# A change to a kernel

A Trainium2 kernel in raw Bass. Each change is traced through the code before it is run; then its result is given, and at the end why.

## The inputs

From the reference program:

~~~python
kernel_name = 'mk_prb_d1_jaxref_r8_c63ea5'
~~~

The reference program's inputs, by name, type and shape:

~~~text
L0_attn_x: float32 [4, 1024, 128]
L0_attn_W_attn: float32 [128, 384]
L0_attn_b_attn: float32 [384]
L0_attn_W_proj: float32 [128, 128]
L0_attn_b_proj: float32 [128]
L0_attn_score_gain: float32 []
L0_ffn_gate_w: float32 [128, 8]
L0_ffn_gate_b: float32 [8]
L0_ffn_w1: float32 [8, 128, 256]
L0_ffn_b1: float32 [8, 256]
L0_ffn_w2: float32 [8, 128, 256]
L0_ffn_b2: float32 [8, 256]
L0_ffn_wg: float32 [8, 256, 256]
L0_ffn_bg: float32 [8, 256]
L0_ffn_w3: float32 [8, 256, 128]
L0_ffn_b3: float32 [8, 128]
~~~

## The kernel

This version passes the check below. Parts that the changes do not touch are left out, as marked.

~~~python
from contextlib import ExitStack
import concourse.bass as bass
from concourse import mybir
F32 = mybir.dt.float32
BF16 = mybir.dt.bfloat16
I32 = mybir.dt.int32
ALU = mybir.AluOpType
ACT = mybir.ActivationFunctionType
AX = mybir.AxisListType.X
P = 128
LN_EPS = 1e-5
SMALL = 1e-6
HUGE = 1e30
TINY = 1e-37
HALF = 512
TERMS = ((0, 3, 0), (3, 5, 1), (5, 6, 2))
NK = 6
VW = 10
SUM_R, SUM_U = 8, 9
def wait(engine, semaphore, value):
    if isinstance(value, int) and value <= 0:
        return
    engine.wait_ge(semaphore, value)
def layer_kernel(nc, x, w_attn, b_attn, w_proj, b_proj, score_gain, gate_w, gate_b, w_expert, out):
    B, T, C = x.shape
    E, _, WW = w_expert.shape
    F = 2 * P
    H = 16
    D = C // H
    N = B * T
    NT = N // P
    TB = T // P
    assert C == P and D == 8 and F == 2 * P
    TOPK = 2
    R = 2 * P
# ... lines 36 to 40 left out
    NQ = B * H // 4
    CH = T // HALF
    STEPS = [(c, j) for c in range(CH) for j in range(TB) if P * j < HALF * (c + 1)]
    NS = len(STEPS)
    LOW = [max(0, P * j - HALF * c) for c, j in STEPS]
# ... lines 46 to 74 left out
    PIECE_AT, PIECE_COUNT = [[] for _ in range(ALL)], [{"V": 0, "A": 0}]
# ... lines 76 to 85 left out
    NU, AVLAG = 4, 2
    NXT, NWB, NYB = 6, 3, 4
# ... lines 88 to 97 left out
    NE = B - 1
# ... lines 99 to 104 left out
    for n in range(ALL):
        takers += [("piece", m) for m, _ in PIECE_AT[n]] + [("score", 4 * n + g) for g in range(2 if NARROW[n % NS] else 4)]
        for kind, i in FFN_AT[n]:
            takers += [("m1", i), ("m2", i)] if kind == "m" else [(kind, i)]
        takers += [("sums", b) for b in side(n, S_TURN)]
        takers += [("proj", CH * b + c) for c in range(CH) for b in side(n, S_PROJ + c)]
# ... lines 111 to 116 stand in the diff
            return ctx.enter_context(nc.sbuf_tensor(name, shape, dt))
        def sem(name):
# ... lines 119 to 125 stand in the diff
        r_d = dram("scales", [NE, H, TB, P])
# ... lines 127 to 132 stand in the diff
        by_tile = sb("same_expert_earlier_tile", [P, 2, NT + 1, E], BF16)
        causal = sb("causal", [P, P])
        usel = sb("usel", [P, VW])
# ... lines 136 to 138 left out
        iota_x = sb("iota_x", [P, NX + 1])
        wa = sb("wa", [P, 3 * C + E])
        wp = sb("wp", [P, C])
# ... lines 142 to 147 stand in the diff
        gain = sb("gain", [P, 1])
        gsign = sb("gsign", [P, 4])
        xn_row = sb("xn_row", [P, NT, XW])
        xn = xn_row[:, :, 0:C]
        xt_all = sb("xt_all", [P, 2 * NXT, XW])
        row_to = [sb(f"row_to{i}", [P, 4], I32) for i in range(2)]
        logit = sb("logit", [P, NT, E])
# ... lines 155 to 160 left out
        def late(name, shape, dt=F32):
            return weights.enter_context(nc.sbuf_tensor(name, shape, dt))
        wb = [late(f"wb{i}", [P, WW]) for i in range(NWB)]
        xT = [late(f"xT{i}", [P, 2, R]) for i in range(2)]
        x1 = [late(f"x1_{i}", [P, 2, R]) for i in range(2)]
        zT = [late(f"zT{i}", [P, 2, 2, R]) for i in range(2)]
        sT = [late(f"sT{i}", [P, 2, 2, R]) for i in range(2)]
# ... lines 168 to 177 stand in the diff
        parts = [weights.enter_context(nc.sbuf_tensor(f"parts{b}", [P, 2, 3, T], BF16)) for b in (0, 2)]
        parts.append(weights.enter_context(nc.sbuf_tensor("parts3", [P, 2, 3, T], BF16)))
        weights.close()
# ... lines 181 to 183 left out
        mrow, sums, fw = sb("mrow", [P, 1, H, TB]), sb("sums", [P, 2, P]), sb("fw", [P, 3, P])
        yT, scale = sb("yT", [P, T]), sb("scale", [P, T])
        sb("rest_of_early", [P, 6 * T + B * T - NT * C - 6 * P - 2 * T - pad])
# ... lines 187 to 205 stand in the diff
        s_ready, u_ready, w_done, w_mask = sem("scores_ready"), sem("u_ready"), sem("w_done"), sem("w_masked")
        r_ready = [sem(f"r_ready{i}") for i in range(NU)]
        used = sem("u_and_r_used")
        acc_ev = sem("acc_evacuated")
        y_out, s_out = [sem("y_stored0"), sem("y_stored1")], [sem("sums_stored0"), sem("sums_stored1")]
        p_ready, p_used = sem("piece_ready"), {"V": sem("piece_used_vec"), "A": sem("piece_used_act")}
        fx = [sem(f"ffn_x_in{i}") for i in range(NXT)]
        fy = [sem(f"ffn_y_out{i}") for i in range(2)]
        mm = {n: sem(f"ffn_{n}_done") for n in ("tx", "m1", "m2", "ga", "gb", "my")}
# ... lines 215 to 218 left out
        sc_out, sc_in = sem("scales_stored"), sem("scales_in")
        y_in, yn_ready, proj = [sem(f"y_in{b}") for b in range(B)], sem("yn_ready"), sem("proj")
        x_again, res_x, res_y = sem("x_in_again"), sem("x_and_bias"), sem("attention_added")
        res_p, res_v = sem("experts_added_pool"), sem("experts_added_vec")
        gathered = [sem(f"gathered{b}") for b in range(B)]
        res_out = sem("result_out")
        phase = ExitStack()
        def tmp(name, shape, dt=F32):
            return phase.enter_context(nc.sbuf_tensor(name, shape, dt))
# ... lines 228 to 233 stand in the diff
        rt.insert(4, None)
        m_b = tmp("m_b", [P, NT, E], BF16)
        n_b = tmp("n_b", [P, 2, P], BF16)
        eq = [tmp(f"eq{i}", [P, E, 8 >> i]) for i in range(4)]
        rs = tmp("rs", [P, 12, NT])
        rx = tmp("rx", [P, NX + 1, E])
        rxs = tmp("rxs", [P, NX + 1])
# ... lines 241 to 250 stand in the diff
        W = [tmp(f"W{i}", [P, 4, HALF]) for i in range(NU)]
        yq = [tmp(f"yq{i}", [P, CH, HALF]) for i in range(2)]
        yb = [tmp(f"yb{i}", [P, 4, C]) for i in range(2)]
        assert 2 * CH * HALF + NYB * 2 * C <= 3 * T
        if 3 * T - 2 * CH * HALF - NYB * 2 * C:
            tmp("rest_of_parts", [P, 3 * T - 2 * CH * HALF - NYB * 2 * C])
        junk = {e: [tmp(f"junk_{e}{i}", [P, HALF], BF16) for i in range(2)] for e in "VA"}
# ... lines 258 to 264 stand in the diff
        flat = [bk[:, :, :].rearrange("p a n -> p (a n)") for bk in bank]
        row = lambda v: v.rearrange("(a n) -> a n", a=1)
# ... lines 267 to 277 stand in the diff
        def score(n, g):
            w = HALF - LOW[n % NS]
            if not NARROW[n % NS]:
# ... lines 281 to 300 left out
        def piece_sums(engine, b, to):
            for e in "VA":
                wait(engine, p_used[e], PIECE_COUNT[NP * 4 * (b + 1)][e])
            wait(engine, ms_t, b)
            by_n = msum[:, :, :, :].rearrange("p (b q) g n -> p n b (q g)", b=B)
            bs = slice(b, b + 1)
            for n in range(TB):
                if n == TB - 1:
                    engine.memset(to[:, :, :, n], 0.0).then_inc(m_row, 1)
                elif TB - 1 + n < MCOLS:
# ... lines 311 to 335 stand in the diff
            for b in range(B):
                wait(sp, x_in[b % 2], b // 2 * 16)
                sp.dma_start(x_t[:, b * TB:(b + 1) * TB, :], x_v[:, b * TB:(b + 1) * TB, :]).then_inc(x_in[b % 2], 16)
            sp.wait_ge(c_pool, 13)
            xs_t = xs_d.rearrange("(i p m) c -> i p m c", p=P, m=2)
            for k in range(NYB):
                tiles = xs_t[k::NYB].rearrange("i p m c -> p i (m c)")
# ... lines 343 to 368 stand in the diff
                    sp.dma_start(s_q[q, k], yq[par][at::32, :, :].rearrange("g c n -> g (c n)")).then_inc(s_out[par], 16)
# ... lines 370 to 388 stand in the diff
                        te[0:1, i:i + 3], engines=[mybir.EngineType.SP],
                        min_val=0, max_val=E - 1, skip_runtime_bounds_check_because="te is a minimum with E - 1")[1]
                if i >= NWB:
# ... lines 392 to 399 left out
            T_AT = [max(SCATTERS // PER_STEP + 1, STEP_OF["tx", i // 2] - 4) for i in range(NX)]
            for n in range(ALL):
                q, at = divmod(n, NS)
# ... lines 403 to 409 stand in the diff
                    if T_AT[i] == n:
                        if i == 0:
# ... lines 412 to 415 left out
                for b in side(n, S_SUMS + 1):
                    for par in range(2):
                        sp.wait_ge(s_out[par], 64 * (b + 1) + par)
# ... lines 419 to 471 left out
        def _(pool):
# ... lines 473 to 497 left out
            pool.tensor_tensor(eq[0][:, :, :], of_e[:, :, 0:8], of_e[:, :, 8:16], ALU.add).then_inc(c_tile, 1)
            for k, w in enumerate((4, 2, 1)):
                pool.wait_ge(c_tile, k + 1)
                pool.tensor_tensor(eq[k + 1][:, :, 0:w], eq[k][:, :, 0:w], eq[k][:, :, w:2 * w], ALU.add).then_inc(c_tile, 1)
            pool.wait_ge(c_tile, 4)
            for k in range(2):
                pool.tensor_copy(by_tile[:, k, :, :], eq[3][:, :, 0].unsqueeze(1).to_broadcast([P, NT + 1, E])).then_inc(c_tile, 1)
            for k in range(2):
# ... lines 506 to 514 stand in the diff
                if t == 0:
                    wait(pool, xs_out, 16 * k * NT)
# ... lines 517 to 522 left out
            def x_and_bias(b):
                pool.wait_ge(x_again, 16)
                pool.wait_ge(w_late, 48)
                some = xr[:, b * TB:(b + 1) * TB, :]
# ... lines 527 to 549 left out
            for n in range(ALL):
# ... lines 551 to 566 left out
                for p in range(2):
                    if by_pool(n, p):
# ... lines 569 to 572 left out
                        some = slot[:, 2 * p:2 * p + 2, 0:w]
# ... lines 574 to 584 left out
        def _(act):
# ... lines 586 to 588 left out
            act.dma_start(bv[:, :], rows_of(row(b_attn[2 * C:3 * C]), C)).then_inc(w_in, 16)
            act.dma_start(wa[:, 3 * C:], gate_w).then_inc(w_in, 16)
            act.dma_start(bgate[:, :], rows_of(row(gate_b), E)).then_inc(w_late, 16)
            act.dma_start(wp[:, :], w_proj).then_inc(w_late, 16)
            act.dma_start(bp[:, :], rows_of(row(b_proj), C)).then_inc(w_late, 16)
            def root(k, tiles):
                act.wait_ge(ln_v, LN_VAR[k])
                act.activation(lnw[:, 1, tiles], lnw[:, 0, tiles], ACT.Sqrt).then_inc(ln_s, 1)
# ... lines 597 to 638 stand in the diff
            def evacuate(kind, k):
                if kind == "tx":
                    n = len(tiles_of(k))
                    act.wait_ge(mm["tx"], k + 1)
                    wait(act, mm["m2"], 2 * k - 2)
                    act.copy(xT[k % 2][:, 0:n, :].rearrange("p m t -> p (m t)"), bank_of("tx", k)[:, 0:n * R]).then_inc(ev["tx"], 1)
                if kind == "m":
                    act.wait_ge(mm["m1"], k + 1)
                    wait(act, ev["m2"], k - 1)
                    for h in range(2):
                        last = act.activation(x1[k % 2][:, h, :], bank_of("m1", k)[:, h * R:(h + 1) * R], ACT.Identity,
                                              bias=wb[k % NWB][:, IN_B1 + h:IN_B1 + h + 1])
                    last.then_inc(ev["m1"], 1)
                if kind in ("ga", "gb"):
                    h = int(kind == "gb")
                    act.wait_ge(mm[kind], k + 1)
                    wait(act, mm["my"], k - 1)
                    for i in tiles_of(k):
                        last = act.activation(sT[k % 2][:, h, i % 2, :], bank_of(kind, k)[:, i % 2 * R:(i % 2 + 1) * R], ACT.Silu,
                                              bias=wb[i % NWB][:, IN_BG + h:IN_BG + h + 1])
                    last.then_inc(ev[kind], 1)
            for n in range(ALL + AVLAG + 2):
                y = n - AVLAG - 1
                if y >= 0 and y % NS in ENDS:
# ... lines 663 to 669 stand in the diff
                    act.copy(yq[q % 2][:, STEPS[y % NS][0], :], acc).then_inc(acc_ev, 1)
                if n < ALL:
                    for m, e in PIECE_AT[n]:
                        if e == "A":
                            act.wait_ge(p_ready, m + 1)
                            k_th, at = PIECE_COUNT[m]["A"], 0
                            wait(act, p_used["A"], k_th - 1)
# ... lines 677 to 692 left out
                for p in range(2):
                    if 0 <= y < ALL and not by_pool(y, p):
# ... lines 695 to 698 left out
                        some = W[y % NU][:, 2 * p:2 * p + 2, 0:HALF - LOW[y % NS]]
                        act.activation(some, some, ACT.Square).then_inc(r_ready[y % NU], 1)
        @block.tensor
        def _(pe):
# ... lines 703 to 774 stand in the diff
                return last
            def ffn(kind, k):
                if kind == "m":
# ... lines 778 to 780 left out
                    for part, at in (("m1", IN_W1), ("m2", IN_W2)):
                        wait_bank(pe, part, k)
# ... lines 783 to 787 left out
                to = bank_of(kind, k)
# ... lines 789 to 794 left out
                for i in tiles_of(k):
                    w, at = wb[i % NWB], i % 2 * R
# ... lines 797 to 804 left out
                    if kind == "my":
                        for m in range(2):
                            cols = slice(at + m * C, at + (m + 1) * C)
                            for h in range(2):
                                last = pe.matmul(to[:, cols], sT[k % 2][:, h, i % 2, m * P:(m + 1) * P],
# ... lines 810 to 821 stand in the diff
                        for g, t, k, w, _ in PIECES[m % NP]:
                            last = pe.matmul(piece(m)[:, at:at + w], QS[par][in_rows[g % 2], g // 2, P * t:P * (t + 1)],
# ... lines 824 to 832 left out
                if n < ALL:
# ... lines 834 to 839 left out
                    for c in range(CH):
                        for b in side(n, S_PROJ + c):
                            pe.wait_ge(yn_ready, b + 1)
                            wait_bank(pe, "proj", CH * b + c)
                            for t in range(TB // CH):
                                at = (c * (TB // CH) + t) * P
# ... lines 846 to 880 left out
                last.then_inc(proj, 1)
        @block.vector
# ... lines 883 to 894 stand in the diff
            def following(instruction):
                in_order[0] += 1
                instruction.then_inc(ln_v, 1)
                vec.wait_ge(ln_v, in_order[0])
            def mean_and_var(b):
                vec.wait_ge(x_in[b % 2], 16 * (b // 2 + 1))
                for t in range(b * TB, (b + 1) * TB):
                    last = vec.bn_stats(st[:, t, :], x_t[:, t, :])
                following(last)
# ... lines 904 to 910 stand in the diff
                vec.wait_ge(ln_s, k + 1)
                following(vec.reciprocal(lnw[:, 2, tiles], lnw[:, 1, tiles]))
                following(vec.tensor_tensor(lnw[:, 3, tiles], lnw[:, 0, tiles], lnw[:, 2, tiles], ALU.mult))
# ... lines 914 to 942 stand in the diff
                instructions[-1].then_inc(route, 1)
                vec.wait_ge(route, steps[0])
# ... lines 945 to 951 stand in the diff
            chain(vec.tensor_reduce(rs[:, 1, :], rt[1][:, :, :], AX, ALU.min))
            chain(vec.tensor_tensor(rt[2][:, :, :], e_of, by_e(rs[:, 1, :]), ALU.is_equal))
# ... lines 954 to 958 left out
            chain(vec.tensor_tensor(rt[5][:, :, :], e_of, by_e(rs[:, 3, :]), ALU.is_equal),
                  vec.tensor_tensor(rs[:, 4, :], rs[:, 2, :], rs[:, 0, :], ALU.subtract))
# ... lines 961 to 969 stand in the diff
            a, k = 0, 1
            for b_ in (1, 2, 3):
# ... lines 972 to 982 left out
            chain(*[vec.tensor_tensor(to, rt[3][:, :, :], chosen[:, :, :], ALU.mult)
                    for to, chosen in ((rt[0][:, :, :], rt[2]), (rt[1][:, :, :], rt[5]))])
# ... lines 985 to 1006 stand in the diff
            vec.tensor_tensor(gsign[:, 3:4], gsign[:, 2:3], gsign[:, 2:3], ALU.mult).then_inc(s_gain, 1)
            vec.wait_ge(s_gain, 5)
            def evacuate(kind, k):
                if kind == "m":
                    vec.wait_ge(mm["m2"], k + 1)
                    vec.wait_ge(ev["m1"], k + 1)
                    wait(vec, mm["gb"], k // 2 - 1)
# ... lines 1014 to 1017 left out
                if kind == "my":
                    vec.wait_ge(mm["my"], k + 1)
                    wait(vec, fy[k % 2], 64 * (k // 2))
                    for i in tiles_of(k):
                        at = slice(i % 2 * 2, i % 2 * 2 + 2)
# ... lines 1023 to 1044 left out
            for n in range(ALL):
                for m, e in PIECE_AT[n]:
                    if e == "V":
                        vec.wait_ge(p_ready, m + 1)
                        k_th, at = PIECE_COUNT[m]["V"], 0
# ... lines 1050 to 1072 left out
                for c in range(CH):
                    for b in side(n, S_PROJ + c):
                        vec.wait_ge(proj, CH * b + c + 1)
                        vec.wait_ge(res_x, b + 1)
                        some = xr[:, b * TB + c * TB // CH:b * TB + (c + 1) * TB // CH, :]
# ... lines 1078 to 1094 left out
            for c in range(CH):
                vec.wait_ge(proj, CH * NE + c + 1)
                some = xr[:, NE * TB + c * TB // CH:NE * TB + (c + 1) * TB // CH, :]
# ... lines 1098 to 1100 left out
def expert_rows(np, w1, b1, w2, b2, wg, bg, w3, b3):
    E, C, F = w1.shape
# ... lines 1103 to 1105 left out
def kernel(**inputs):
# ... lines 1107 to 1112 left out
    for name, a in [(n, inputs[n]) for n in _INS] + [("experts", expert_rows(np, *of_ffn))]:
# ... lines 1114 to 1117 left out
        args.append(nc.dram_tensor("in_" + name, a.shape, mybir.dt.from_np(a.dtype), kind="ExternalInput").ap())
    shape = np.asarray(inputs["L0_attn_x"]).shape
    args.append(nc.dram_tensor("out", shape, F32, kind="ExternalOutput").ap())
# ... lines 1121 to 1123 left out
~~~

## The check

Each version is built for the chip and then run in the instruction-level simulator with its race detector on. The run must end, and the outputs must be finite and agree with the reference within bounds. A version can fail by a data race, a semaphore race, a deadlock, NaN or inf, wrong values, a read of memory that it has not written, or a refusal by the build. The simulator fills memory that was never written with NaN and refuses most reads of bytes that still belong to an earlier tile. The race detector takes semaphore waits and drains, with what follows from them, as order. Queue order serves between TensorE's matmuls and transposes, except in the row-tile case below; on another engine it does not order a compute instruction's write after an earlier compute instruction's read, whatever the distance. It also counts as data races, when nothing orders them, two engines on one PSUM bank and 32-partition quadrant, reads included; two matmuls from different row tiles of one tiling mode into one bank and quadrant; and two Pool instructions in which different Q7 cores both read or both write the same 16 partitions, the cores being counted from each operand's start partition. A wait on an engine's compute instruction covers its earlier compute instructions. Most reads of SBUF or PSUM bytes last written under another tensor's name are refused, padding included.

## Change 1, to the kernel above

~~~diff
--- before.py
+++ after.py
@@ -111,6 +111,14 @@
     PLACE = {who: k for k, who in enumerate(takers)}
     B_POOL = 2
     ROUTE_M, ROUTE_PLACES, ROUTE_STEPS = 12, 24, 27
+    QUAD_LOADS = 2 * (1 + 3 + 2 * 2 + 2) + 1
+    CASTS = [(0, 1, 0), (0, 0, 0), (0, 1, 1), (0, 0, 1), (0, 1, 2), (0, 0, 2), (1, 1, 0), (1, 0, 0), (1, 1, 1), (1, 0, 1),
+             (1, 1, 2), (1, 0, 2)] + [(b, k, p) for b in (2, 3) for p in range(3) for k in (1, 0)]
+    LESS = [who for who in CASTS if who[2] < 2]
+    cast_of = lambda b, k, p: CASTS.index((b, k, p)) + 1
+    less_of = lambda b, k, p: LESS.index((b, k, p)) + 1
+    KQ_AT = {(0, 1): 0, (0, 0): 1, (1, 1): 0, (1, 0): 1, (2, 1): 3, (2, 0): 0, (3, 1): 1, (3, 0): 3}
+    KQ_PRIOR = {(1, 1): (0, 1), (1, 0): (0, 0), (2, 0): (1, 1), (3, 1): (1, 0), (3, 0): (2, 1)}
     ctx = ExitStack()
     with ctx:
         def sb(name, shape, dt=F32):
@@ -119,7 +127,7 @@
             return ctx.enter_context(nc.semaphore(name))
         def dram(name, shape, dt=F32):
             return nc.dram_tensor(name, shape, dt, kind="Internal").ap()
-        qk_d = dram("qk_stacked", [2, B * P, NK, T], BF16)
+        qk_d = dram("qk_parts", [2, B * P, 3, T], BF16)
         v_d = dram("v_stationary", [NQ, P, TB, 4 * VW])
         y_d = dram("attention_of_v", [B * H, D, T])
         s_d = dram("sums_of_r_and_u", [2, B * H, T])
@@ -127,6 +135,8 @@
         xs_d = dram("sorted_x", [NX * R, XW])
         ys_d = dram("weighted_y", [N * TOPK + NYB * R, C])
         ident = sb("ident", [P, P])
+        minus = [sb(f"minus_{n}", [P, P], BF16) for n in "qk"]
+        gneg = sb("gneg", [P, 1])
         ones = sb("ones", [P, P])
         tri = sb("earlier", [P, P], BF16)
         ones_b = sb("ones_b", [P, P], BF16)
@@ -142,6 +152,7 @@
         bq = sb("bq", [P, 1])
         bq_s = sb("bq_s", [P, 1])
         bv = sb("bv", [P, C])
+        wv, bv_q = sb("wv", [P, C + E]), sb("bv_q", [P, C])
         sel = sb("sel", [P, TB, C])
         bgate = sb("bgate", [P, E])
         bp = sb("bp", [P, C])
@@ -168,10 +179,9 @@
         weights.close()
         xr = xn
         x_t = weights.enter_context(nc.sbuf_tensor("x_t", [P, NT, C], F32))
-        qkf = x_t[:, :, :].rearrange("p n c -> p (n c)").rearrange("p (a s t) -> p a s t", a=2, s=2)
         early = weights.enter_context(ExitStack())
         early.enter_context(nc.sbuf_tensor("before_vb", [P, 3 * T], F32))
-        vb = [early.enter_context(nc.sbuf_tensor(f"vb{i}", [P, 4, TB, 4, VW], F32)) for i in range(2)]
+        vb = [early.enter_context(nc.sbuf_tensor(f"vb{i}", [P, 4, TB, VW, 4], F32)) for i in range(2)]
         early.enter_context(nc.sbuf_tensor("behind_vb", [P, 3 * T - 2 * 4 * TB * 4 * VW], F32))
         xnT_all = early.enter_context(nc.sbuf_tensor("xnT_all", [P, B, T], F32))
         early.close()
@@ -187,19 +197,18 @@
         xt = [xt_all[:, 2 * i:2 * i + 2, :] for i in range(NXT)]
         bank = [ctx.enter_context(nc.psum_tensor(f"bank{i}", [P, 2, HALF], F32)) for i in range(4)]
         c_pool, c_vec, c_tile = sem("constants_pool"), sem("constants_vec"), sem("tile_constants")
+        wv_set = sem("v_weights_set")
         w_in, w_ffn = sem("small_weights_in"), [sem(f"expert_in{i}") for i in range(NWB)]
         x_in, w_late = [sem("x_in0"), sem("x_in1")], sem("late_weights_in")
-        xn_ready = sem("xn_ready")
+        xn_ready = [sem(f"xn_ready{b}") for b in range(B)]
         s_gain = sem("gain_sign")
         ln_v, ln_s = sem("ln_vector"), sem("ln_sqrt")
         tr_done, xnT_ready = sem("xn_transposed"), sem("xnT_ready")
         q_mm, k_mm, v_mm = sem("q_mm"), sem("k_mm"), sem("v_mm")
-        qk_f = sem("qk_float_ready")
         v_ev, lg_ev, k_mean, m_mm = sem("v_evacuated"), sem("logits_evacuated"), sem("k_mean"), sem("k_mean_mm")
-        part_a, part_b = sem("part_rounded"), sem("second_part_rounded_vec")
-        part_v, part_p = [[sem(f"{n}_{e}") for e in ("pool", "vec")] for n in ("part_rest", "last_part_rounded")]
+        minus_set, part_cast, part_less = sem("minus_set"), sem("part_rounded"), sem("part_taken_off")
         part_out = [sem(f"parts_stored{b}") for b in range(B)]
-        v_out = [sem("v_stored0"), sem("v_stored1")]
+        v_out = [sem(f"v_stored{b}") for b in range(B)]
         route, r_mm, r_exp = sem("route"), sem("route_mm"), sem("route_exp")
         z_out, row_end, xs_out = sem("xs_emptied"), sem("row_ends"), sem("xs_scattered")
         qk_in = [sem("quad_in0"), sem("quad_in1")]
@@ -228,6 +237,7 @@
         st = tmp("st", [P, NT, 6])
         mv = tmp("mv", [P, NT, 2])
         lnw = tmp("lnw", [P, 5, NT])
+        shift = tmp("shift", [P, NT])
         ksum = tmp("ksum", [P, B])
         k_off = tmp("k_off", [P, B])
         rt = [tmp(f"rt{i}", [P, NT, E]) for i in range(6) if i != 4]
@@ -241,10 +251,8 @@
         rc = tmp("rc", [P, E, NLIM])
         rce = tmp("rce", [P, 4, E])
         phase.close()
-        phase.enter_context(nc.sbuf_tensor("before_rest", [P, NU * 4 * HALF - 2 * T], F32))
-        qk0 = tmp("qk0", [P, 2, T])
-        rest = [tmp(f"rest{i}", [P, 2, T]) for i in range(2)]
-        tmp("before_parts1", [P, NU * 4 * HALF - 4 * T])
+        phase.enter_context(nc.sbuf_tensor("before_vb2", [P, 2 * NU * 4 * HALF - 2 * 4 * TB * 4 * VW], F32))
+        vb += [tmp(f"vb{i}", [P, 4, TB, VW, 4]) for i in (2, 3)]
         parts.insert(1, tmp("parts1", [P, 2, 3, T], BF16))
         phase.close()
         U = [tmp(f"U{i}", [P, 4, HALF]) for i in range(NU)]
@@ -258,7 +266,7 @@
         QS = [tmp(f"QS{i}", [P, 2, T], BF16) for i in range(2)]
         KS = [tmp(f"KS{i}", [P, 2, T], BF16) for i in range(2)]
         in_rows = [slice(64 * r, 64 * r + NK * D) for r in range(2)]
-        VS = [tmp(f"VS{i}", [P, TB, 4, VW]) for i in range(2)]
+        VS = [tmp(f"VS{i}", [P, TB, VW, 4]) for i in range(2)]
         phase.close()
         x_v = x.rearrange("b (t p) c -> p (b t) c", p=P)
         out_v = out.rearrange("b (t p) c -> p (b t) c", p=P)
@@ -267,11 +275,11 @@
         s_q = s_d.rearrange("k (q g) t -> q k g t", g=4)
         VG = C + E
         in_bank = HALF // VG
-        v_banks = lambda par: [(t, min(in_bank, TB - t), (bank[par][:, 0, :], bank[par][:, 1, :], bank[2][:, par, :])[t // in_bank])
-                               for t in range(0, TB, in_bank)]
+        V_CHUNKS = [(b, t, min(in_bank, TB - t)) for b in range(B) for t in range(0, TB, in_bank)]
+        v_bank = lambda k: bank[2][:, k % 2, :]
         v_tiles = lambda at, n: at[:, 0:n * VG].rearrange("p (t c) -> p t c", c=VG)
-        v_bias = bv[:, :].unsqueeze(1).to_broadcast([P, TB, C])
-        qk_q = qk_d.rearrange("s (q hh r d) k t -> s q r (d k) hh t", hh=2, r=2, d=D)
+        v_bias = bv_q[:, :].unsqueeze(1).to_broadcast([P, TB, C])
+        qk_q = qk_d.rearrange("s (q hh r d) k t -> s q r d k hh t", hh=2, r=2, d=D)
         def rows_of(ap, n):
             return ap.to_broadcast([P, n])
         bank_of = lambda *who: bank[PLACE[who] % NBANK // 2][:, PLACE[who] % NBANK % 2, :]
@@ -311,25 +319,8 @@
                     engine.tensor_tensor(to[:, :, :, n], by_n[:, n, bs, :], by_n[:, TB - 1 + n, bs, :], ALU.add).then_inc(m_row, 1)
                 else:
                     engine.tensor_copy(to[:, :, :, n], by_n[:, n, bs, :]).then_inc(m_row, 1)
-        rounds = [(0, 0), (0, 1), (1, 0), (2, 0), (1, 1), (3, 0), (2, 1)]
-        rounded = lambda b, n, s: 2 * rounds.index((b, n)) + 2 - s
-        B_PARTS = 3
-        by_vec = lambda b: int(b >= B_PARTS)
-        taken = lambda b, s: 2 * (b - B_PARTS * by_vec(b)) + 2 - s
-        qk_at = lambda b, s: qk0[:, s, :] if b == 0 else qkf[:, b % 2, s, :]
-        LN_VAR = (3, 15)
-        def take_off(engine, b, s, n):
-            e, par = by_vec(b), b % 2
-            if n == 0:
-                engine.wait_ge(part_a, rounded(b, 0, s))
-                if b >= 2:
-                    engine.wait_ge(part_p[0], taken(b - 2, s))
-                engine.tensor_tensor(rest[par][:, s, :], qk_at(b, s), parts[b][:, s, 0, :], ALU.subtract).then_inc(part_v[e], 1)
-            else:
-                engine.wait_ge(*((part_b, taken(b, s)) if e else (part_a, rounded(b, 1, s))))
-                engine.wait_ge(part_v[e], taken(b, s))
-                engine.tensor_tensor(parts[b][:, s, 2, :], rest[par][:, s, :], parts[b][:, s, 1, :],
-                                     ALU.subtract).then_inc(part_p[e], 1)
+        LN_VAR = (3, 11, 22)
+        LN_SCALE, LN_SHIFT = (8, 16, 27), 17
         block = ctx.enter_context(nc.Block())
         @block.sync
         def _(sp):
@@ -343,26 +334,27 @@
                 sp.dma_start(tiles, xt[k].rearrange("p m c -> p (m c)").unsqueeze(1).to_broadcast([P, tiles.shape[1], 2 * XW]),
                              ).then_inc(z_out, 16)
             def store_v(b):
-                sp.wait_ge(v_ev, b + 1)
-                for hq in range(4):
-                    sp.dma_start(v_d[b * 4 + hq].rearrange("p t n -> p (t n)"),
-                                 vb[b % 2][:, hq].rearrange("p t g n -> p (t g n)")).then_inc(v_out[b % 2], 16)
+                sp.wait_ge(c_vec, 2 + 2 * B + 1)
+                sp.wait_ge(v_ev, (b + 1) * len(V_CHUNKS) // B)
+                sp.dma_start(v_d[b * 4:(b + 1) * 4].rearrange("q p t n -> p q (t n)"),
+                             vb[b][:, :, :, :, :].rearrange("p q t n g -> p q (t n g)")).then_inc(v_out[b], 16)
             def store_parts(b):
-                of_b = parts[b]
-                for n in range(3):
-                    for s in (1, 0):
-                        if n == 2:
-                            sp.wait_ge(part_p[by_vec(b)], taken(b, s))
-                        else:
-                            sp.wait_ge(*((part_b, taken(b, s)) if n and by_vec(b) else (part_a, rounded(b, n, s))))
-                        k, to, part = TERMS[2 - n if s else n]
-                        some = of_b[:, 1, 0:to - k, :] if s else of_b[:, 0, part:part + 1, :].to_broadcast([P, to - k, T])
-                        sp.dma_start(qk_d[s, b * P:(b + 1) * P, k:to, :], some).then_inc(part_out[b], 16)
-            def load_quad(q, par):
-                for r in range(2):
-                    sp.dma_start(QS[par][in_rows[r], :, :], qk_q[0, q, r]).then_inc(qk_in[par], 16)
-                    sp.dma_start(KS[par][in_rows[r], :, :], qk_q[1, q, r]).then_inc(qk_in[par], 16)
-                sp.dma_start(VS[par][:, :, :, :].rearrange("p t g n -> p t (g n)"), v_d[q]).then_inc(qk_in[par], 16)
+                for s in (1, 0):
+                    sp.wait_ge(part_cast, cast_of(b, s, 2))
+                    sp.dma_start(qk_d[s, b * P:(b + 1) * P, :, :], parts[b][:, s, :, :]).then_inc(part_out[b], 16)
+            def load_rows(q, par, r):
+                at = 64 * r
+                for k, to, part in TERMS:
+                    n = to - k
+                    if n == 3:
+                        sp.dma_start(KS[par][at:at + n * D, :, :], qk_q[1, q, r].rearrange("d k hh t -> (d k) hh t")).then_inc(qk_in[par], 16)
+                    for i in range(n):
+                        if n < 3:
+                            sp.dma_start(KS[par][at + i:at + n * D:n, :, :], qk_q[1, q, r][:, i, :, :]).then_inc(qk_in[par], 16)
+                        sp.dma_start(QS[par][at + i:at + n * D:n, :, :], qk_q[0, q, r][:, part, :, :]).then_inc(qk_in[par], 16)
+                    at += n * D
+            def load_v(q, par):
+                sp.dma_start(VS[par][:, :, :, :].rearrange("p t n g -> p t (n g)"), v_d[q]).then_inc(qk_in[par], 16)
             def store_quad(q, par):
                 sp.wait_ge(acc_ev, (q + 1) * CH)
                 for k, at in enumerate((SUM_R, SUM_U)):
@@ -370,19 +362,25 @@
                 for g in range(4):
                     sp.dma_start(y_d[q * 4 + g], yq[par][32 * g:32 * g + D, :, :].rearrange("p c n -> p (c n)"),
                                  ).then_inc(y_out[par], 16)
+            store_parts(0)
             store_v(0)
             store_v(1)
-            store_parts(0)
+            sp.wait_ge(part_out[0], 32)
+            sp.wait_ge(v_out[0], 16)
+            for r in range(2):
+                load_rows(0, 0, r)
+            load_v(0, 0)
             store_v(2)
             store_v(3)
-            sp.wait_ge(part_out[0], 96)
-            sp.wait_ge(v_out[0], 64 + 1)
-            load_quad(0, 0)
-            load_quad(1, 1)
-            for b in range(1, B):
+            store_parts(1)
+            for r in range(2):
+                load_rows(1, 1, r)
+            load_v(1, 1)
+            for b in range(2, B):
                 store_parts(b)
             for b in range(B):
-                sp.wait_ge(part_out[b], 96)
+                sp.wait_ge(part_out[b], 32)
+                sp.wait_ge(v_out[b], 16)
             def load_expert(i):
                 if i % 3 == 0:
                     chosen[:] = nc.values_load_multi_w_load_instructions(
@@ -403,7 +401,10 @@
                 if at == 3 and 0 < q < NQ - 1:
                     store_quad(q - 1, (q - 1) % 2)
                     sp.wait_ge(used, q * NS)
-                    load_quad(q + 1, (q - 1) % 2)
+                    load_rows(q + 1, (q - 1) % 2, 0)
+                if at == 5 and 0 < q < NQ - 1:
+                    load_rows(q + 1, (q - 1) % 2, 1)
+                    load_v(q + 1, (q - 1) % 2)
                 for i in range(NX):
                     if W_AT[i] == n:
                         load_expert(i)
@@ -506,9 +507,10 @@
                 pool.wait_ge(c_tile, 5 + k)
                 pool.affine_select(out=by_tile[:, k, :, :], in_=by_tile[:, k, :, :], compare_op=ALU.is_gt, fill=0.0,
                                    base=-P * k, pattern=[[E, NT + 1], [1, E]], channel_multiplier=-1).then_inc(c_tile, 1)
-            for b, n in ((0, 0), (0, 1), (1, 0), (2, 0), (1, 1), (2, 1)):
-                for s in (1, 0):
-                    take_off(pool, b, s, n)
+            pool.wait_ge(ln_v, LN_SCALE[2])
+            for t in range(2 * TB, 3 * TB):
+                last = pool.tensor_scalar(xn[:, t, :], x_t[:, t, :], mv[:, t, 0:1], lnw[:, 3, t:t + 1], ALU.subtract, ALU.mult)
+            last.then_inc(xn_ready[2], 1)
             pool.wait_ge(z_out, 16 * 4)
             pool.wait_ge(route, ROUTE_STEPS)
             def scatter(k, t):
@@ -597,42 +599,67 @@
             def keep_xnT(b):
                 act.wait_ge(tr_done, b + 1)
                 act.activation(xnT_all[:, b, :], flat[3], ACT.Identity, accum_out=ksum[:, b:b + 1]).then_inc(xnT_ready, 1)
-            def keep_qk(b):
+            def k_center(b):
                 act.wait_ge(m_mm, b + 1)
-                act.activation(k_off[:, b:b + 1], bank[2][:, int(b == 0), 0:1], ACT.Copy, scale=-1.0 / T).then_inc(k_mean, 1)
-                act.wait_ge(k_mm, b + 1)
-                act.wait_ge(k_mean, b + 1)
-                act.activation(qk_at(b, 1), flat[int(b == 0)], ACT.Identity, bias=k_off[:, b:b + 1]).then_inc(qk_f, 1)
-                act.wait_ge(q_mm, b + 1)
-                act.activation(qk_at(b, 0), flat[3], ACT.Identity, scale=gsign[:, 0:1], bias=bq_s[:, 0:1]).then_inc(qk_f, 1)
-            def round_part(b, n):
-                for s in (1, 0):
-                    act.wait_ge(*((part_v[0], taken(b, s)) if n else (qk_f, 2 * b + 2 - s)))
-                    act.copy(parts[b][:, s, n, :], rest[b % 2][:, s, :] if n else qk_at(b, s)).then_inc(part_a, 1)
+                act.activation(k_off[:, b:b + 1], bank[KQ_AT[b, 0]][:, 0, 0:1], ACT.Copy, scale=-1.0 / T).then_inc(k_mean, 1)
+            def part(b, s, p):
+                if p:
+                    act.wait_ge(part_less, less_of(b, s, p - 1))
+                else:
+                    act.wait_ge(k_mm if s else q_mm, b + 1)
+                if s:
+                    act.wait_ge(k_mean, b + 1)
+                    act.activation(parts[b][:, 1, p, :], flat[KQ_AT[b, 1]], ACT.Identity, bias=k_off[:, b:b + 1]).then_inc(part_cast, 1)
+                else:
+                    act.activation(parts[b][:, 0, p, :], flat[KQ_AT[b, 0]], ACT.Identity, scale=gsign[:, 0:1],
+                                   bias=bq_s[:, 0:1]).then_inc(part_cast, 1)
             root(0, slice(0, TB))
             act.wait_ge(w_in, 16 * 5)
             act.activation(gsign[:, 0:1], gain[:, :], ACT.Sign).then_inc(s_gain, 1)
             act.activation(gsign[:, 1:2], gain[:, :], ACT.Abs).then_inc(s_gain, 1)
             act.wait_ge(s_gain, 1)
             act.activation(bq_s[:, :], bq[:, :], ACT.Copy, scale=gsign[:, 0:1]).then_inc(s_gain, 1)
+            act.activation(gneg[:, :], gsign[:, 0:1], ACT.Copy, scale=-1.0).then_inc(minus_set, 1)
+            for to, some in ((wv[:, 0:C], wa[:, 2 * C:3 * C]), (bv_q[:, :], bv[:, :])):
+                act.copy(to.rearrange("p (q d g) -> p q d g", q=4, d=D), some.rearrange("p (q g d) -> p q d g", q=4, d=D)).then_inc(wv_set, 1)
+            act.copy(wv[:, C:C + E], wa[:, 3 * C:3 * C + E]).then_inc(wv_set, 1)
+            act.wait_ge(c_pool, 13)
+            act.activation(minus[1][:, :], ident[:, :], ACT.Copy, scale=-1.0).then_inc(minus_set, 1)
+            act.wait_ge(minus_set, 1)
+            act.activation(minus[0][:, :], ident[:, :], ACT.Copy, scale=gneg[:, 0:1]).then_inc(minus_set, 1)
             act.wait_ge(s_gain, 3)
             keep_xnT(0)
-            root(1, slice(TB, NT))
-            keep_qk(0)
-            round_part(0, 0)
-            for b in range(1, B):
-                keep_xnT(b)
-            round_part(0, 1)
-            keep_qk(1)
-            round_part(1, 0)
-            keep_qk(2)
-            for stored in v_out:
-                act.wait_ge(stored, 64 * (B // 2) + 1)
-            round_part(2, 0)
-            round_part(1, 1)
-            keep_qk(3)
-            round_part(3, 0)
-            round_part(2, 1)
+            root(1, slice(TB, 2 * TB))
+            k_center(0)
+            act.wait_ge(ln_v, LN_SHIFT)
+            for t in range(TB, 2 * TB):
+                last = act.activation(xn[:, t, :], x_t[:, t, :], ACT.Identity, scale=lnw[:, 3, t:t + 1], bias=shift[:, t:t + 1])
+            last.then_inc(xn_ready[1], 1)
+            part(0, 1, 0)
+            part(0, 0, 0)
+            root(2, slice(2 * TB, NT))
+            keep_xnT(1)
+            for p in (1, 2):
+                part(0, 1, p)
+                part(0, 0, p)
+            keep_xnT(2)
+            k_center(1)
+            part(1, 1, 0)
+            keep_xnT(3)
+            part(1, 0, 0)
+            for p in (1, 2):
+                part(1, 1, p)
+                part(1, 0, p)
+            for b in (0, 1):
+                act.wait_ge(v_out[b], 16)
+            k_center(2)
+            for p in range(3):
+                part(2, 1, p)
+                part(2, 0, p)
+            k_center(3)
+            for p in range(3):
+                part(3, 1, p)
+                part(3, 0, p)
             act.wait_ge(route, ROUTE_M)
             act.activation(rs[:, 5, :], rs[:, 4, :], ACT.Exp).then_inc(r_exp, 1)
             act.wait_ge(route, ROUTE_STEPS)
@@ -663,7 +690,7 @@
                     q = y // NS
                     act.wait_ge(used, y + 1)
                     if q == 0:
-                        act.wait_ge(part_out[1], 96)
+                        act.wait_ge(part_out[1], 32)
                     if q >= 2:
                         act.wait_ge(y_out[q % 2], 64 * (q // 2) + q % 2)
                         act.wait_ge(s_out[q % 2], 32 * (q // 2) + q % 2)
@@ -703,72 +730,103 @@
             pe.wait_ge(c_pool, 13)
             pe.wait_ge(w_in, 16 * 5)
             def turn_xn(b):
-                pe.wait_ge(xn_ready, b + 1)
+                pe.wait_ge(xn_ready[b], 1)
+                wait(pe, xnT_ready, b)
                 for t in range(TB):
                     last = pe.transpose(flat[3][:, t * P:(t + 1) * P], xn[:, b * TB + t, :], ident[:, :])
                 last.then_inc(tr_done, 1)
-            def v_and_logits(b):
-                for t, n, at in v_banks(b % 2):
-                    for k in range(n):
-                        last = pe.matmul(at[:, k * VG:(k + 1) * VG], xnT_all[:, b, (t + k) * P:(t + k + 1) * P],
-                                         wa[:, 2 * C:3 * C + E], start=True, stop=True)
+            def v_and_logits(k):
+                b, t, n = V_CHUNKS[k]
+                pe.wait_ge(xnT_ready, b + 1)
+                pe.wait_ge(wv_set, 3)
+                wait(pe, v_ev, k - 1)
+                wait(pe, lg_ev, k - 1)
+                for i in range(n):
+                    last = pe.matmul(v_bank(k)[:, i * VG:(i + 1) * VG], xnT_all[:, b, (t + i) * P:(t + i + 1) * P],
+                                     wv[:, :], start=True, stop=True)
                 last.then_inc(v_mm, 1)
             def k_sum(b):
-                pe.matmul(bank[2][:, int(b == 0), 0:1], wa[:, C:2 * C], ksum[:, b:b + 1], start=True, stop=True).then_inc(m_mm, 1)
+                pe.wait_ge(xnT_ready, b + 1)
+                if (b, 0) in KQ_PRIOR:
+                    pe.wait_ge(part_cast, cast_of(*KQ_PRIOR[b, 0], 2))
+                pe.matmul(bank[KQ_AT[b, 0]][:, 0, 0:1], wa[:, C:2 * C], ksum[:, b:b + 1], start=True, stop=True).then_inc(m_mm, 1)
             def k_or_q(b, s):
+                if (b, s) in KQ_PRIOR:
+                    pe.wait_ge(part_cast, cast_of(*KQ_PRIOR[b, s], 2))
+                elif b:
+                    pe.wait_ge(xnT_ready, B)
+                if s == 0:
+                    pe.wait_ge(k_mean, b + 1)
                 for c in range(CH):
-                    last = pe.matmul(bank[int(b == 0) if s else 3][:, c, :], wa[:, s * C:(s + 1) * C],
+                    last = pe.matmul(bank[KQ_AT[b, s]][:, c, :], wa[:, s * C:(s + 1) * C],
                                      xnT_all[:, b, c * HALF:(c + 1) * HALF], start=True, stop=True)
                 last.then_inc(k_mm if s else q_mm, 1)
+            def less(b, s, p):
+                pe.wait_ge(part_cast, cast_of(b, s, p))
+                for c in range(CH):
+                    last = pe.matmul(bank[KQ_AT[b, s]][:, c, :], minus[s][:, :], parts[b][:, s, p, c * HALF:(c + 1) * HALF],
+                                     start=False, stop=True, skip_group_check=True)
+                last.then_inc(part_less, 1)
             turn_xn(0)
-            pe.wait_ge(xnT_ready, 1)
             k_sum(0)
             k_or_q(0, 1)
             k_or_q(0, 0)
+            turn_xn(1)
             v_and_logits(0)
-            pe.wait_ge(qk_f, 2)
-            turn_xn(1)
-            pe.wait_ge(xnT_ready, 2)
+            pe.wait_ge(minus_set, 3)
+            less(0, 1, 0)
+            less(0, 0, 0)
+            v_and_logits(1)
+            less(0, 1, 1)
+            less(0, 0, 1)
             turn_xn(2)
-            v_and_logits(1)
-            pe.wait_ge(xnT_ready, 3)
+            k_or_q(1, 1)
+            k_sum(1)
+            v_and_logits(2)
             turn_xn(3)
-            pe.wait_ge(v_ev, 1)
-            v_and_logits(2)
-            pe.wait_ge(xnT_ready, 4)
-            pe.wait_ge(v_ev, 2)
+            k_or_q(1, 0)
             v_and_logits(3)
-            pe.wait_ge(v_ev, 3)
-            k_sum(1)
-            k_or_q(1, 1)
-            k_or_q(1, 0)
-            pe.wait_ge(qk_f, 3)
+            less(1, 1, 0)
+            for k in (4, 5, 6):
+                v_and_logits(k)
+            less(1, 0, 0)
+            for k in (7, 8):
+                v_and_logits(k)
+            less(1, 1, 1)
+            for k in (9, 10, 11):
+                v_and_logits(k)
+            less(1, 0, 1)
+            k_or_q(2, 1)
             k_sum(2)
-            k_or_q(2, 1)
-            pe.wait_ge(qk_f, 4)
             k_or_q(2, 0)
+            less(2, 1, 0)
+            k_or_q(3, 1)
+            less(2, 0, 0)
             pe.wait_ge(route, ROUTE_M)
+            pe.wait_ge(v_ev, len(V_CHUNKS))
             pe.wait_ge(c_tile, 8)
             m_all = m_b[:, :, :].rearrange("p t e -> p (t e)")
             for k in range(2):
-                last = pe.matmul(bank[1][:, 1, k * P:(k + 1) * P], m_all[:, k * P:(k + 1) * P], ones_b[:, :], start=True, stop=True)
+                last = pe.matmul(bank[2][:, 1, k * P:(k + 1) * P], m_all[:, k * P:(k + 1) * P], ones_b[:, :], start=True, stop=True)
             last.then_inc(r_mm, 1)
+            less(2, 1, 1)
             pe.wait_ge(route, ROUTE_M + 1)
             for k in range(2):
-                pe.matmul(bank[1][:, 0, 0:(NT + 1) * E], n_b[:, k, :], by_tile[:, k, :, :].rearrange("p t e -> p (t e)"),
+                pe.matmul(bank[2][:, 0, 0:(NT + 1) * E], n_b[:, k, :], by_tile[:, k, :, :].rearrange("p t e -> p (t e)"),
                           start=(k == 0), stop=False)
-            pe.matmul(bank[1][:, 0, 0:NT * E], tri[:, :], m_all, start=False, stop=True).then_inc(r_mm, 1)
-            pe.wait_ge(qk_f, 5)
+            pe.matmul(bank[2][:, 0, 0:NT * E], tri[:, :], m_all, start=False, stop=True).then_inc(r_mm, 1)
+            less(2, 0, 1)
             k_sum(3)
-            k_or_q(3, 1)
-            pe.wait_ge(qk_f, 6)
             k_or_q(3, 0)
+            for p in range(2):
+                less(3, 1, p)
+                less(3, 0, p)
             def average(n, p, of_u):
                 q, (c, j), lo = n // NS, STEPS[n % NS], LOW[n % NS]
                 for r in range(2):
                     g = 2 * p + r
                     last = pe.matmul(acc[32 * g:32 * g + VW, lo:HALF],
-                                     usel[:, :] if of_u else VS[q % 2][:, j, g, :],
+                                     usel[:, :] if of_u else VS[q % 2][:, j, :, g],
                                      (U if of_u else W)[n % NU][:, g, 0:HALF - lo],
                                      start=(j == 0 and of_u == bool(p)), stop=(n % NS in ENDS and of_u != bool(p)),
                                      skip_group_check=True)
@@ -810,12 +868,12 @@
                                                  w[:, IN_W3 + h * C:IN_W3 + (h + 1) * C], start=(h == 0), stop=(h == 1))
                 last.then_inc(mm[kind], 1)
             pe.wait_ge(route, ROUTE_PLACES)
-            pe.wait_ge(qk_f, 2 * B)
+            pe.wait_ge(part_cast, len(CASTS))
             for n in range(ALL + AVLAG):
                 q, par = n // NS, n // NS % 2
                 if n < ALL:
                     if n % NS == 0:
-                        pe.wait_ge(qk_in[par], (q // 2 + 1) * (16 * 5))
+                        pe.wait_ge(qk_in[par], (q // 2 + 1) * 16 * QUAD_LOADS)
                     for m, _ in PIECE_AT[n]:
                         wait_bank(pe, "piece", m)
                         at = 0
@@ -883,12 +941,11 @@
         def _(vec):
             vec.memset(usel[:, :], 0.0).then_inc(c_vec, 1)
             vec.memset(msum[:, :, :, :], 0.0).then_inc(c_vec, 1)
-            for par in range(2):
-                vec.memset(vb[par][:, :, :, :, :], 0.0).then_inc(c_vec, 1)
-            vec.wait_ge(c_vec, 4)
+            for of_b in vb:
+                vec.memset(of_b[:, :, :, SUM_R, :], 1.0).then_inc(c_vec, 1)
+                vec.memset(of_b[:, :, :, SUM_U, :], 0.0).then_inc(c_vec, 1)
+            vec.wait_ge(c_vec, 2)
             vec.memset(usel[:, SUM_U:SUM_U + 1], 1.0).then_inc(c_vec, 1)
-            for par in range(2):
-                vec.memset(vb[par][:, :, :, :, SUM_R], 1.0).then_inc(v_out[par], 1)
             for n, stored in enumerate((y_out, s_out)):
                 vec.memset(k_off[:, n:n + 1], 0.0).then_inc(stored[1], 1)
             in_order = [0]
@@ -904,7 +961,7 @@
                 for t in range(b * TB, (b + 1) * TB):
                     last = vec.bn_aggr(mv[:, t, :], st[:, t, :])
                 following(last)
-            def normalised(k, b0, b1):
+            def scale_of(k, b0, b1):
                 tiles = slice(b0 * TB, b1 * TB)
                 following(vec.tensor_scalar(lnw[:, 0, tiles], mv[:, tiles, 1], LN_EPS, None, ALU.add))
                 assert in_order[0] == LN_VAR[k], in_order
@@ -914,29 +971,36 @@
                 following(vec.tensor_tensor(lnw[:, 4, tiles], lnw[:, 3, tiles], lnw[:, 1, tiles], ALU.add))
                 following(vec.reciprocal(lnw[:, 2, tiles], lnw[:, 4, tiles]))
                 following(vec.tensor_scalar(lnw[:, 3, tiles], lnw[:, 2, tiles], 2.0, None, ALU.mult))
-                for b in range(b0, b1):
-                    for t in range(b * TB, (b + 1) * TB):
-                        last = vec.tensor_scalar(xn[:, t, :], x_t[:, t, :], mv[:, t, 0:1], lnw[:, 3, t:t + 1], ALU.subtract, ALU.mult)
-                    last.then_inc(xn_ready, 1)
+                assert in_order[0] == LN_SCALE[k], in_order
+            def normalised(b):
+                for t in range(b * TB, (b + 1) * TB):
+                    last = vec.tensor_scalar(xn[:, t, :], x_t[:, t, :], mv[:, t, 0:1], lnw[:, 3, t:t + 1], ALU.subtract, ALU.mult)
+                last.then_inc(xn_ready[b], 1)
+            by_quad = lambda ap: ap.rearrange("p t (q n) -> p t q n", q=4)
+            def keep_v_and_logits(k):
+                b, t, n = V_CHUNKS[k]
+                vec.wait_ge(v_mm, k + 1)
+                at = v_tiles(v_bank(k), n)
+                vec.tensor_tensor(logit[:, b * TB + t:b * TB + t + n, :], at[:, :, C:VG],
+                                  bgate[:, :].unsqueeze(1).to_broadcast([P, n, E]), ALU.add).then_inc(lg_ev, 1)
+                vec.tensor_tensor(vb[b][:, :, t:t + n, 0:D, :].rearrange("p q t d g -> p t q (d g)"), by_quad(at[:, :, 0:C]),
+                                  by_quad(v_bias[:, 0:n, :]), ALU.add).then_inc(v_ev, 1)
             mean_and_var(0)
-            normalised(0, 0, 1)
-            for b in range(1, B):
-                mean_and_var(b)
-            normalised(1, 1, B)
+            scale_of(0, 0, 1)
+            normalised(0)
+            mean_and_var(1)
+            scale_of(1, 1, 2)
+            batch1 = slice(TB, 2 * TB)
+            following(vec.scalar_tensor_tensor(shift[:, batch1], mv[:, batch1, 0], -1.0, lnw[:, 3, batch1], ALU.mult, ALU.mult))
+            assert in_order[0] == LN_SHIFT, in_order
+            mean_and_var(2)
+            mean_and_var(3)
+            scale_of(2, 2, 4)
+            normalised(3)
             vec.wait_ge(w_late, 48)
-            vec.wait_ge(w_in, 16 * 5)
-            for b in range(B):
-                par = b % 2
-                vec.wait_ge(v_mm, b + 1)
-                vec.wait_ge(v_out[par], 64 * (b // 2) + 1)
-                heads = lambda ap, hq: ap[:, :, hq * 4 * D:(hq + 1) * 4 * D].rearrange("p t (g d) -> p t g d", d=D)
-                for t, n, at in v_banks(par):
-                    vec.tensor_tensor(logit[:, b * TB + t:b * TB + t + n, :], v_tiles(at, n)[:, :, C:VG],
-                                      bgate[:, :].unsqueeze(1).to_broadcast([P, n, E]), ALU.add).then_inc(lg_ev, 1)
-                    for hq in range(4):
-                        last = vec.tensor_tensor(vb[par][:, hq, t:t + n, :, 0:D], heads(v_tiles(at, n), hq),
-                                                 heads(v_bias[:, 0:n, :], hq), ALU.add)
-                last.then_inc(v_ev, 1)
+            vec.wait_ge(wv_set, 3)
+            for k in range(len(V_CHUNKS)):
+                keep_v_and_logits(k)
             steps = [0]
             def chain(*instructions):
                 steps[0] += 1
@@ -945,7 +1009,7 @@
             by_e = lambda v: v.unsqueeze(2).to_broadcast([P, NT, E])
             e_of = iota8[:, :].unsqueeze(1).to_broadcast([P, NT, E])
             vec.wait_ge(c_pool, 13)
-            vec.wait_ge(lg_ev, B * len(v_banks(0)))
+            vec.wait_ge(lg_ev, len(V_CHUNKS))
             chain(vec.tensor_reduce(rs[:, 0, :], logit[:, :, :], AX, ALU.max))
             chain(vec.tensor_tensor(rt[0][:, :, :], logit[:, :, :], by_e(rs[:, 0, :]), ALU.is_equal))
             chain(vec.tensor_tensor(rt[1][:, :, :], rt[0][:, :, :], e_of, ALU.mult))
@@ -961,9 +1025,9 @@
             chain(vec.tensor_tensor(m_b[:, :, :], rt[2][:, :, :], rt[5][:, :, :], ALU.add))
             assert steps[0] == ROUTE_M, steps
             vec.wait_ge(r_mm, 1)
-            chain(vec.tensor_copy(n_b[:, :, :].rearrange("p k n -> p (k n)"), bank[1][:, 1, 0:NT * E]))
+            chain(vec.tensor_copy(n_b[:, :, :].rearrange("p k n -> p (k n)"), bank[2][:, 1, 0:NT * E]))
             vec.wait_ge(r_mm, 2)
-            before = bank[1][:, 0, 0:(NT + 1) * E].rearrange("p (t e) -> p t e", e=E)
+            before = bank[2][:, 0, 0:(NT + 1) * E].rearrange("p (t e) -> p t e", e=E)
             chain(vec.tensor_tensor(rc[:, :, :], before[:, NT, :].unsqueeze(2).to_broadcast([P, E, NLIM]),
                                     iota_t[:, :].unsqueeze(1).to_broadcast([P, E, NLIM]), ALU.is_gt))
             chain(vec.tensor_reduce(rce[:, 0, :], rc[:, :, :], AX, ALU.add))
@@ -985,22 +1049,13 @@
             chain(*[vec.tensor_reduce(rs[:, 7 + k, :], rt[k][:, :, :], AX, ALU.add) for k in range(TOPK)])
             chain(vec.tensor_copy(pos[:, :, :], rs[:, 7:9, :]))
             assert steps[0] == ROUTE_PLACES, steps
-            def parts_of(b):
-                for s in (1, 0):
-                    take_off(vec, b, s, 0)
-                for s in (1, 0):
-                    vec.wait_ge(part_v[1], taken(b, s))
-                    vec.tensor_copy(parts[b][:, s, 1, :], rest[b % 2][:, s, :]).then_inc(part_b, 1)
-                for s in (1, 0):
-                    take_off(vec, b, s, 1)
-            for b in range(B_PARTS, B):
-                parts_of(b)
             vec.wait_ge(r_exp, 1)
             chain(vec.tensor_scalar(rs[:, 6, :], rs[:, 5, :], 1.0, None, ALU.add))
             chain(vec.reciprocal(prob[:, :, 0], rs[:, 6, :]))
             chain(vec.tensor_tensor(prob[:, :, 1], rs[:, 5, :], prob[:, :, 0], ALU.mult))
             assert steps[0] == ROUTE_STEPS, steps
-            vec.wait_ge(part_p[0], 2 * B_PARTS)
+            for b in (2, 3):
+                vec.wait_ge(v_out[b], 16)
             vec.wait_ge(s_gain, 2)
             vec.reciprocal(gsign[:, 2:3], gsign[:, 1:2]).then_inc(s_gain, 1)
             vec.wait_ge(s_gain, 4)
~~~

### Trace

1. Hunks in order.
- Constants: `QUAD_LOADS`, `CASTS`, `LESS`, `KQ_AT`, `KQ_PRIOR`.
- `qk_d` becomes [2, B*P, 3, T]. New tiles `minus`, `gneg`, `wv`, `bv_q`, `shift`.
- `qkf`, `qk0` and `rest` go. `vb` has four buffers in layout (q, t, n, g); vb2 and vb3 sit at the end of the U/W span.
- Semaphores: `xn_ready[b]`, `v_out[b]`, `wv_set`, `minus_set`, `part_cast`, `part_less` come in; `qk_f`, `part_a/b/v/p` go.
- V goes through bank[2] in chunks. Stores and quad loads are rewritten.
- Pool normalises batch 2 and ACT batch 1. PE subtracts parts in PSUM.
- Routing matmuls move to bank[2]. DVE evacuates per chunk, and `parts_of` goes.

2. Sizes. `m_all` has 2*P columns, so NT*E=256; with `iota8`, E=8, NT=32, TB=8, T=1024, B=4. `VG`=136 and `in_bank`=3, so each batch has chunks (0,3), (3,3), (6,2), 12 in all.

3. Do the `ln_v` constants match? `mean_and_var(0)` gives 2, the add 3, then 4 to 8. Batch 1: 10, 11, 16. The shift is 17. Batches 2 and 3 give 21, the add 22, the end 27. These are (3,11,22), (8,16,27) and 17. Root k waits on its own add.

4. Do ACT's casts come in the order of `CASTS`? ACT runs (0,1,0),(0,0,0), then p=1,2 for batch 0: 6. Batch 1 gives 7 to 12 in the order K, Q per p. Batches 2 and 3 are K, Q per p: 24. PE's `less` calls run 0: four, 1: (K,0),(Q,0),(K,1),(Q,1), then 2 and 3 likewise: 16, equal to `LESS`. `k_mm`, `q_mm` and `m_mm` rise by batch.

5. Can PE and ACT block each other?
- `k_or_q(0,0)` needs k_mean 1. ACT's `k_center(0)` follows root(1), which needs only DVE.
- `turn_xn(1)` needs ACT's xn batch 1, which follows `k_center(0)`.
- `k_or_q(1,1)` needs cast 5, which needs less 3, issued earlier. `k_sum(1)` needs cast 6 and less 4, also earlier.
- `turn_xn(3)` needs xnT_ready 3; `keep_xnT(2)` precedes `k_center(1)`.
- `k_sum(2)` needs cast 11, hence less 7, issued. `k_or_q(2,0)` needs k_mean 3, after ACT's waits on v_out[0] and [1]. SP stores those after cast 6 and v_ev 3 and 6, all earlier.
- `k_or_q(3,1)` needs cast 12, hence less 8. `k_sum(3)` needs cast 17, hence less 11, issued just before.
- `k_or_q(3,0)` needs k_mean 4, after cast 18, hence less 12. No cycle.

6. PSUM sharing. Transposes use bank 3 and each waits for `xnT_ready`. K2 takes bank 3 after `xnT_ready, B`. Q2 takes bank 0 after cast (1,1,2), K3 bank 1 after (1,0,2), Q3 bank 3 after (2,1,2). `k_sum` uses one column of Q's bank, and `k_or_q(b,0)` waits for ACT's read with `pe.wait_ge(k_mean, b + 1)`. Chunk k waits for v_ev and lg_ev of k-2. Routing in bank[2] waits for `v_ev, len(V_CHUNKS)`, and n_b and `before` lie in different banks. The main loop waits for `ROUTE_PLACES` and `part_cast` 24.

7. Does `start=False` add? The PSUM page says a matmul without first_mm adds where the bits are set. `k_or_q` with `start=True` covers all 512 columns of each bank and sets them, and nothing clears them until the last cast. ACT reads leave them.

8. Arithmetic. K: PSUM - part, then + k_off gives the remainder. Q: `minus[0]` is -sign on the diagonal; sign*(q - sign*part) + bq_s = sign*q + bq_s - part. The diagonals are exact in BF16. `minus_set` reaches 3 before the first `less`, and `minus_set, 1` covers gneg.

9. The overlaid memory. Early span: x_t 0..4T, before_vb/parts0 4T..7T, vb0 and vb1 7T..9.5T under parts2 7T..10T, and xnT_all 10T..14T under parts3 10T..13T. ACT waits for both v_outs before `part(2,...)`. Does parts3 kill xnT batches still in use? It covers batches 0 to 2. `part(3,1,0)` waits for k_mm 4, after all V chunks and `k_or_q(2,0)` on PE, whose matmuls complete in order. `k_or_q(3,0)` reads batch 3 at 13T, which is outside.

10. vb2 and vb3 occupy floats 13824..16384, the tail of W. DVE waits for v_out[2] and [3] before the main loop. parts1 starts at 16384 as before, and its store is awaited by `part_out[1], 32`. ACT's k_off reads end before `part_cast` 24, which PE awaits before any score. The small tmp tiles lie far below 13824.

11. vb contents. Memsets fill rows 8 and 9 and the adds fill 0..7, so all 10 are written. c_vec counts 2+8+1=11, and SP waits for 11. `vec.wait_ge(c_vec, 2)` orders the usel memset, since one engine's compute increments come in sequence. Values: wv and bv_q are permuted to (q d g), the add writes (d g) per q, and PE reads `VS[...][:, j, :, g]`. The head order agrees. The add has at most three free dimensions.

12. Quad loads. Per r: first term 1 K + 3 Q, second 2+2, third 1+1, so 10; twice plus V is 21 = `QUAD_LOADS`. Rows `at + i:at + 24:3` give 8 partitions, and the groups 24+16+8=48 fill `in_rows`. K rows with n=3 are (d k); Q repeats its part. The products are Q0·(K0,K1,K2), Q1·(K0,K1), Q2·K0. The partition step is in dim 0, where the DMA page takes partitions from. Stores give 2 increments, so 32. Quads 0 to 3 need batch 0 only, which is awaited first; later ones follow all the waits. The reload waits for `used`.

13. Normalised rows. ACT batch 1 uses scale and shift = -mean*scale after ln_v 17, and Pool batch 2 waits for 27. Both work on SBUF with per-partition scalars. Scatter reads them after the route, which follows v_mm, which follows each xn_ready on PE. Expert weights over x_t follow all part_out waits, hence all x_t reads. wv and bv_q are read after `wv_set, 3`.

14. Persistent growth is about 1.6 KB per partition, and the total cannot be formed from the printed lines. Hidden lines could still name a removed semaphore; none is seen. Two more semaphores are small against the 256 on the core, of which some are reserved.

15. Weighing. No fault was found. The riskiest access is parts3 over xnT_all, closed by ACT's wait on `k_mm` 4 behind the PE order; next is parts2 over vb0/vb1, closed by `act.wait_ge(v_out[b], 16)`. The remaining doubt is unseen space. The forecast is a pass.

Verdict before the run: it passes the check (chance of passing: 80 in 100).

### Result

The version passed the check. It also gave the right result on a Trainium2 chip.

## Why change 1 passed

A near version failed with a data race:

~~~text
PsumBankConflict: PSUM bank conflict (core 0): PE WRITE(bank2) and the earlier DVE READ(bank2) both use PSUM bank 5, partitions 0-31, and nothing orders them: the earlier instruction is DVE instruction #116 and engine PE is only synchronized with DVE instructions through #104.
Prior Instruction I-10863 : DVE TensorTensor out=[dt.float32@vb0_set+120:[[1280, 128], [40, 3], [320, 4], [1, 32]]] in=[dt.float32@bank2_set+512:[[1024, 128], [136, 3], [1, 128]], dt.float32@bv_q_set:[[128, 128], [0, 3], [1, 128]]] op=AluOpType.add  update:S[v_evacuated]++1
[cut]
~~~

From that version to this one:

~~~diff
--- before.py
+++ after.py
@@ -602,5 +602,5 @@
             def k_center(b):
                 act.wait_ge(m_mm, b + 1)
-                act.activation(k_off[:, b:b + 1], bank[2][:, 1, HALF - B + b:HALF - B + b + 1], ACT.Copy, scale=-1.0 / T).then_inc(k_mean, 1)
+                act.activation(k_off[:, b:b + 1], bank[KQ_AT[b, 0]][:, 0, 0:1], ACT.Copy, scale=-1.0 / T).then_inc(k_mean, 1)
             def part(b, s, p):
                 if p:
@@ -748,5 +748,7 @@
             def k_sum(b):
                 pe.wait_ge(xnT_ready, b + 1)
-                pe.matmul(bank[2][:, 1, HALF - B + b:HALF - B + b + 1], wa[:, C:2 * C], ksum[:, b:b + 1], start=True, stop=True).then_inc(m_mm, 1)
+                if (b, 0) in KQ_PRIOR:
+                    pe.wait_ge(part_cast, cast_of(*KQ_PRIOR[b, 0], 2))
+                pe.matmul(bank[KQ_AT[b, 0]][:, 0, 0:1], wa[:, C:2 * C], ksum[:, b:b + 1], start=True, stop=True).then_inc(m_mm, 1)
             def k_or_q(b, s):
                 if (b, s) in KQ_PRIOR:
@@ -754,4 +756,6 @@
                 elif b:
                     pe.wait_ge(xnT_ready, B)
+                if s == 0:
+                    pe.wait_ge(k_mean, b + 1)
                 for c in range(CH):
                     last = pe.matmul(bank[KQ_AT[b, s]][:, c, :], wa[:, s * C:(s + 1) * C],
@@ -777,9 +781,9 @@
             less(0, 0, 1)
             turn_xn(2)
+            k_or_q(1, 1)
             k_sum(1)
-            k_or_q(1, 1)
-            k_or_q(1, 0)
             v_and_logits(2)
             turn_xn(3)
+            k_or_q(1, 0)
             v_and_logits(3)
             less(1, 1, 0)
@@ -793,9 +797,8 @@
                 v_and_logits(k)
             less(1, 0, 1)
+            k_or_q(2, 1)
             k_sum(2)
-            k_or_q(2, 1)
             k_or_q(2, 0)
             less(2, 1, 0)
-            k_sum(3)
             k_or_q(3, 1)
             less(2, 0, 0)
@@ -814,4 +817,5 @@
             pe.matmul(bank[2][:, 0, 0:NT * E], tri[:, :], m_all, start=False, stop=True).then_inc(r_mm, 1)
             less(2, 0, 1)
+            k_sum(3)
             k_or_q(3, 0)
             for p in range(2):
~~~

The weakest place is the one-column K-sum product, written while the V chunks cycle through both halves of `bank[2]`. In the near version `k_sum` wrote `bank[2][:, 1, HALF - B + b:HALF - B + b + 1]` after waiting only on `xnT_ready`. The message's DVE read is at `bank2_set+512` and writes `vb0_set+120`, which is 3 tiles of 40 floats: chunk 1, batch 0, tiles 3 to 5. The message does not name the PE instruction; it is likely `k_sum(1)`. Only `v_and_logits(3)` would have waited for that chunk. The columns differ, but the check's rule counts one bank and quadrant, and the PSUM page says the same of the chip.

Here the product goes to `bank[KQ_AT[b, 0]][:, 0, 0:1]`, a bank that V never uses. `pe.wait_ge(part_cast, cast_of(*KQ_PRIOR[b, 0], 2))` waits for ACT's last read of the earlier occupant: casts 6, 11 and 17 for batches 1, 2 and 3. `pe.wait_ge(k_mean, b + 1)` keeps Q's matmul, which overwrites that column, behind ACT's read of it. `k_sum(3)` now stands after `less(2, 1, 1)`. Left before `k_or_q(3, 1)` with its new wait, it would need cast 17, which needs that later `less`: a deadlock (not run).

The trace in hindsight. The forecast was right. Step 6 decided it: it put the K sum in Q's bank, ordered by `k_mean`, with step 5 showing that the waits form no cycle. One false phrase in step 6: "Transposes use bank 3 and each waits for `xnT_ready`". `turn_xn(0)` calls `wait(pe, xnT_ready, 0)`, which returns without waiting; bank 3 has no earlier user there, so nothing breaks. Step 10's "far below 13824" rests partly on tile sizes in left-out lines, and step 14 could not form the space total. The pass settles the doubts about space and about removed semaphores named in hidden lines.

To carry over. When a small matmul result is placed in spare columns of a PSUM bank, check that TensorE waits for every other engine's access to that bank and quadrant, not only to those columns, and that the wait added needs nothing issued later on TensorE.
